# Earlier prefetch of the third window group's keys and query identity on the sync queue

A Trainium2 kernel in raw Bass, reviewed for correctness before it was run.

## The reference

~~~python
import numpy as np
import jax
import jax.numpy as jnp
def _softmax(x, axis=-1):
    return jax.nn.softmax(x, axis=axis)
def _gelu(x):
    return jax.nn.gelu(x, approximate=True)
def _silu(x):
    return jax.nn.silu(x)
def _sigmoid(x):
    return jax.nn.sigmoid(x)
def _layernorm(x, axis=-1, eps=1e-05):
    m = jnp.mean(x, axis=axis, keepdims=True)
    v = jnp.var(x, axis=axis, keepdims=True)
    return (x - m) / jnp.sqrt(v + eps)
def _scatter_add(tgt, idx, src, axis=0):
    return tgt.at[idx].add(src)
def _segment_sum(src, seg, n):
    return jax.ops.segment_sum(src, seg, n)
kernel_name = 'mk_conv_seq_d2_conv_nchw256_r4_0afe26'
def setup_inputs(seed: int=0):
    np.random.seed(seed)
    _w = jnp.asarray
    def _rec_inputs():
        import jax
        import jax.numpy as jnp
        _gk = jax.random.key(seed)
        x = -0.0003957 + 1 * jax.random.normal(jax.random.fold_in(_gk, 1), (16, 64, 56, 56), jnp.float32)
        return x
    x = _rec_inputs()
    def _L0_conv_setup():
        import jax, jax.numpy as jnp
        import numpy as np
        B, C, RES, WS, HEADS, GROUPS, MLP_DIM = (16, 64, 56, 7, 8, 16, 256)
        HEAD_DIM = C // HEADS
        N = WS * WS
        def _rel_index(ws):
            coords = np.stack(np.meshgrid(np.arange(ws), np.arange(ws), indexing='ij'), 0).reshape(2, -1)
            rel = (coords[:, :, None] - coords[:, None, :]).transpose(1, 2, 0) + ws - 1
            return jnp.asarray(rel[..., 0] * (2 * ws - 1) + rel[..., 1], jnp.int32)
        def _group_norm(x, w, b, groups, eps=1e-05):
            bn, c, h, ww = x.shape
            xg = x.reshape(bn, groups, c // groups, h, ww)
            m = xg.mean((2, 3, 4), keepdims=True)
            v = xg.var((2, 3, 4), keepdims=True)
            xg = (xg - m) * jax.lax.rsqrt(v + eps)
            return xg.reshape(bn, c, h, ww) * w[None, :, None, None] + b[None, :, None, None]
        def _window_cosine_attn(x, qkv_w, qkv_b, logit_scale, bias_table, rel_index, proj_w, proj_b):
            bn, c, hh, ww = x.shape
            nh, nw = (hh // WS, ww // WS)
            xw = x.reshape(bn, c, nh, WS, nw, WS).transpose(0, 2, 4, 3, 5, 1).reshape(bn * nh * nw, N, c)
            qkv = xw @ qkv_w.T + qkv_b
            qkv = qkv.reshape(-1, N, 3, HEADS, HEAD_DIM).transpose(2, 0, 3, 1, 4)
            q, k, v = (qkv[0], qkv[1], qkv[2])
            qn = q / jnp.clip(jnp.linalg.norm(q, axis=-1, keepdims=True), 1e-12)
            kn = k / jnp.clip(jnp.linalg.norm(k, axis=-1, keepdims=True), 1e-12)
            scale = jnp.exp(jnp.minimum(logit_scale, jnp.log(100.0)))[None, :, None, None]
            attn = jnp.einsum('bhnd,bhmd->bhnm', qn, kn) * scale
            bias = bias_table[rel_index].transpose(2, 0, 1)
            attn = jax.nn.softmax(attn + bias[None], axis=-1)
            out = jnp.einsum('bhnm,bhmd->bhnd', attn, v)
            out = out.transpose(0, 2, 1, 3).reshape(-1, N, c) @ proj_w.T + proj_b
            out = out.reshape(bn, nh, nw, WS, WS, c).transpose(0, 5, 1, 3, 2, 4).reshape(bn, c, hh, ww)
            return out
        key = jax.random.key(seed)
        ks = jax.random.split(key, 8)
        s = 0.02
        return {'x': jax.random.normal(ks[0], (B, C, RES, RES), jnp.float32), 'qkv_w': jax.random.normal(ks[1], (3 * C, C), jnp.float32) * s, 'qkv_b': jnp.zeros((3 * C,), jnp.float32), 'logit_scale': jnp.full((HEADS,), np.log(10.0), jnp.float32), 'bias_table': jax.random.normal(ks[2], ((2 * WS - 1) ** 2, HEADS), jnp.float32) * s, 'rel_index': _rel_index(WS), 'proj_w': jax.random.normal(ks[3], (C, C), jnp.float32) * s, 'proj_b': jnp.zeros((C,), jnp.float32), 'gn1_w': jnp.ones((C,), jnp.float32), 'gn1_b': jnp.zeros((C,), jnp.float32), 'gn2_w': jnp.ones((C,), jnp.float32), 'gn2_b': jnp.zeros((C,), jnp.float32), 'mlp_gn_w': jnp.ones((C,), jnp.float32), 'mlp_gn_b': jnp.zeros((C,), jnp.float32), 'mlp_w1': jax.random.normal(ks[4], (MLP_DIM, C), jnp.float32) * s, 'mlp_b1': jnp.zeros((MLP_DIM,), jnp.float32), 'mlp_w2': jax.random.normal(ks[5], (C, MLP_DIM), jnp.float32) * s, 'mlp_b2': jnp.zeros((C,), jnp.float32)}
    _L0_conv_all = _L0_conv_setup()
    _L0_conv_in = {k: v for k, v in _L0_conv_all.items() if k in ('qkv_w', 'qkv_b', 'logit_scale', 'bias_table', 'rel_index', 'proj_w', 'proj_b', 'gn1_w', 'gn1_b', 'gn2_w', 'gn2_b', 'mlp_gn_w', 'mlp_gn_b', 'mlp_w1', 'mlp_b1', 'mlp_w2', 'mlp_b2')}
    del _L0_conv_all
    def _L1_conv_setup():
        import jax, jax.numpy as jnp
        import numpy as np
        HEADS = 4
        key = jax.random.key(seed)
        k1, k2, k3 = jax.random.split(key, 3)
        b, c, h, w = (4, 64, 16, 16)
        x = jax.random.normal(k1, (b, c, h, w), dtype=jnp.float32)
        w_qkv = jax.random.normal(k2, (3 * c, c), dtype=jnp.float32) * c ** (-0.5)
        w_proj = jax.random.normal(k3, (c, c), dtype=jnp.float32) * c ** (-0.5)
        return {'x': x, 'w_qkv': w_qkv, 'w_proj': w_proj}
    _L1_conv_all = _L1_conv_setup()
    _L1_conv_in = {k: v for k, v in _L1_conv_all.items() if k in ('w_qkv', 'w_proj')}
    del _L1_conv_all
    return {'x': x, 'L0_conv_qkv_w': _L0_conv_in['qkv_w'], 'L0_conv_qkv_b': _L0_conv_in['qkv_b'], 'L0_conv_logit_scale': _L0_conv_in['logit_scale'], 'L0_conv_bias_table': _L0_conv_in['bias_table'], 'L0_conv_rel_index': _L0_conv_in['rel_index'], 'L0_conv_proj_w': _L0_conv_in['proj_w'], 'L0_conv_proj_b': _L0_conv_in['proj_b'], 'L0_conv_gn1_w': _L0_conv_in['gn1_w'], 'L0_conv_gn1_b': _L0_conv_in['gn1_b'], 'L0_conv_gn2_w': _L0_conv_in['gn2_w'], 'L0_conv_gn2_b': _L0_conv_in['gn2_b'], 'L0_conv_mlp_gn_w': _L0_conv_in['mlp_gn_w'], 'L0_conv_mlp_gn_b': _L0_conv_in['mlp_gn_b'], 'L0_conv_mlp_w1': _L0_conv_in['mlp_w1'], 'L0_conv_mlp_b1': _L0_conv_in['mlp_b1'], 'L0_conv_mlp_w2': _L0_conv_in['mlp_w2'], 'L0_conv_mlp_b2': _L0_conv_in['mlp_b2'], 'L1_conv_w_qkv': _L1_conv_in['w_qkv'], 'L1_conv_w_proj': _L1_conv_in['w_proj']}
def reference(x, L0_conv_qkv_w, L0_conv_qkv_b, L0_conv_logit_scale, L0_conv_bias_table, L0_conv_rel_index, L0_conv_proj_w, L0_conv_proj_b, L0_conv_gn1_w, L0_conv_gn1_b, L0_conv_gn2_w, L0_conv_gn2_b, L0_conv_mlp_gn_w, L0_conv_mlp_gn_b, L0_conv_mlp_w1, L0_conv_mlp_b1, L0_conv_mlp_w2, L0_conv_mlp_b2, L1_conv_w_qkv, L1_conv_w_proj):
    import jax
    import jax.numpy as jnp
    def _L0_conv_ref(x, qkv_w, qkv_b, logit_scale, bias_table, rel_index, proj_w, proj_b, gn1_w, gn1_b, gn2_w, gn2_b, mlp_gn_w, mlp_gn_b, mlp_w1, mlp_b1, mlp_w2, mlp_b2):
        import jax, jax.numpy as jnp
        import numpy as np
        B, C, RES, WS, HEADS, GROUPS, MLP_DIM = (16, 64, 56, 7, 8, 16, 256)
        HEAD_DIM = C // HEADS
        N = WS * WS
        def _rel_index(ws):
            coords = np.stack(np.meshgrid(np.arange(ws), np.arange(ws), indexing='ij'), 0).reshape(2, -1)
            rel = (coords[:, :, None] - coords[:, None, :]).transpose(1, 2, 0) + ws - 1
            return jnp.asarray(rel[..., 0] * (2 * ws - 1) + rel[..., 1], jnp.int32)
        def _group_norm(x, w, b, groups, eps=1e-05):
            bn, c, h, ww = x.shape
            xg = x.reshape(bn, groups, c // groups, h, ww)
            m = xg.mean((2, 3, 4), keepdims=True)
            v = xg.var((2, 3, 4), keepdims=True)
            xg = (xg - m) * jax.lax.rsqrt(v + eps)
            return xg.reshape(bn, c, h, ww) * w[None, :, None, None] + b[None, :, None, None]
        def _window_cosine_attn(x, qkv_w, qkv_b, logit_scale, bias_table, rel_index, proj_w, proj_b):
            bn, c, hh, ww = x.shape
            nh, nw = (hh // WS, ww // WS)
            xw = x.reshape(bn, c, nh, WS, nw, WS).transpose(0, 2, 4, 3, 5, 1).reshape(bn * nh * nw, N, c)
            qkv = xw @ qkv_w.T + qkv_b
            qkv = qkv.reshape(-1, N, 3, HEADS, HEAD_DIM).transpose(2, 0, 3, 1, 4)
            q, k, v = (qkv[0], qkv[1], qkv[2])
            qn = q / jnp.clip(jnp.linalg.norm(q, axis=-1, keepdims=True), 1e-12)
            kn = k / jnp.clip(jnp.linalg.norm(k, axis=-1, keepdims=True), 1e-12)
            scale = jnp.exp(jnp.minimum(logit_scale, jnp.log(100.0)))[None, :, None, None]
            attn = jnp.einsum('bhnd,bhmd->bhnm', qn, kn) * scale
            bias = bias_table[rel_index].transpose(2, 0, 1)
            attn = jax.nn.softmax(attn + bias[None], axis=-1)
            out = jnp.einsum('bhnm,bhmd->bhnd', attn, v)
            out = out.transpose(0, 2, 1, 3).reshape(-1, N, c) @ proj_w.T + proj_b
            out = out.reshape(bn, nh, nw, WS, WS, c).transpose(0, 5, 1, 3, 2, 4).reshape(bn, c, hh, ww)
            return out
        h = _window_cosine_attn(x, qkv_w, qkv_b, logit_scale, bias_table, rel_index, proj_w, proj_b)
        h = jax.nn.relu(_group_norm(x + h, gn1_w, gn1_b, GROUPS))
        m = _group_norm(h, mlp_gn_w, mlp_gn_b, GROUPS)
        m = jax.nn.relu(jnp.einsum('bchw,ec->behw', m, mlp_w1) + mlp_b1[None, :, None, None])
        m = jnp.einsum('behw,ce->bchw', m, mlp_w2) + mlp_b2[None, :, None, None]
        z = jax.nn.relu(_group_norm(h + m, gn2_w, gn2_b, GROUPS))
        return z
    def _L1_conv_ref(x, w_qkv, w_proj):
        import jax, jax.numpy as jnp
        import numpy as np
        HEADS = 4
        b, c, h, w = x.shape
        heads = HEADS
        d = c // heads
        scale = d ** (-0.5)
        n = h * w
        qkv = jnp.einsum('oc,bchw->bohw', w_qkv, x)
        q, k, v = jnp.split(qkv.reshape(b, 3 * c, n), 3, axis=1)
        q = q.reshape(b, heads, d, n)
        k = k.reshape(b, heads, d, n)
        v = v.reshape(b, heads, d, n)
        attn = jax.nn.softmax(jnp.einsum('bhdn,bhdm->bhnm', q, k) * scale, axis=-1)
        out = jnp.einsum('bhnm,bhdm->bhdn', attn, v).reshape(b, c, h, w)
        return jnp.einsum('oc,bchw->bohw', w_proj, out) + x
    def _gn(v, G=32, eps=1e-05):
        B_, C_, H_, W_ = v.shape
        g = v.reshape(B_, G, C_ // G, H_, W_)
        m = jnp.mean(g, axis=(2, 3, 4), keepdims=True)
        s = jnp.var(g, axis=(2, 3, 4), keepdims=True)
        return ((g - m) / jnp.sqrt(s + eps)).reshape(v.shape)
    def _ln_c(v, eps=1e-06):
        m = jnp.mean(v, axis=1, keepdims=True)
        s = jnp.var(v, axis=1, keepdims=True)
        return (v - m) / jnp.sqrt(s + eps)
    def _ln_t(v, eps=1e-05):
        m = jnp.mean(v, axis=-1, keepdims=True)
        s = jnp.var(v, axis=-1, keepdims=True)
        return (v - m) / jnp.sqrt(s + eps)
    def _to_tokens(v):
        B_, C_, H_, W_ = v.shape
        return v.reshape(B_, C_, H_ * W_).transpose(0, 2, 1)
    def _from_tokens(t, like):
        B_, C_, H_, W_ = like.shape
        return t.transpose(0, 2, 1).reshape(B_, C_, H_, W_)
    x = _L0_conv_ref(x, L0_conv_qkv_w, L0_conv_qkv_b, L0_conv_logit_scale, L0_conv_bias_table, L0_conv_rel_index, L0_conv_proj_w, L0_conv_proj_b, L0_conv_gn1_w, L0_conv_gn1_b, L0_conv_gn2_w, L0_conv_gn2_b, L0_conv_mlp_gn_w, L0_conv_mlp_gn_b, L0_conv_mlp_w1, L0_conv_mlp_b1, L0_conv_mlp_w2, L0_conv_mlp_b2)
    x = _L1_conv_ref(x, L1_conv_w_qkv, L1_conv_w_proj)
    return x
_drawn_inputs = setup_inputs
def setup_inputs(seed=0):
    import zlib
    import numpy as np
    out = dict(_drawn_inputs(seed))
    spreads = {'L0_conv_qkv_b': (0.0, 0.363),
     'L0_conv_logit_scale': (2.3025851249694824, 0.6),
     'L0_conv_proj_b': (0.0, 0.1),
     'L0_conv_gn1_w': (1.0, 0.2),
     'L0_conv_gn1_b': (0.0, 0.1),
     'L0_conv_gn2_w': (1.0, 0.2),
     'L0_conv_gn2_b': (0.0, 0.1),
     'L0_conv_mlp_gn_w': (1.0, 0.6),
     'L0_conv_mlp_gn_b': (0.0, 2.0),
     'L0_conv_mlp_b1': (0.0, 0.38),
     'L0_conv_mlp_b2': (0.0, 0.1)}
    factors = {'L0_conv_qkv_w': 3.373, 'L0_conv_bias_table': 64.0}
    for name, (base, spread) in spreads.items():
        noise = np.random.default_rng([zlib.crc32(name.encode()), seed]).standard_normal(out[name].shape)
        drawn = base * np.exp(spread * noise) if base else spread * noise
        out[name] = jnp.asarray(drawn.astype(out[name].dtype))
    for name, factor in factors.items():
        out[name] = (out[name] * factor).astype(out[name].dtype)
    return out
~~~

## The kernel before

This version passed the check below.

Parts that the change does not touch are left out, as marked.

~~~python
import concourse.bass as bass
from concourse import mybir
from contextlib import ExitStack
IMAGES, CH, RES, WIN = 16, 64, 56, 7
TOKENS = RES * RES
NWIN = (RES // WIN) ** 2
WTOK = WIN * WIN
GROUPS = RES // WIN
GTOK = TOKENS // GROUPS
H0, D0 = 8, 8
H1, D1 = 4, 16
HID = 256
TABLE = (2 * WIN - 1) ** 2
TILES = -(-TOKENS // 128)
PADTOK = TILES * 128
PAIR = 2 * GTOK
PIECES = 6
STACK = PIECES * D1
SHIFT = 3
EXP_UNITS = TILES * 2
STAGES = 2 * H1
HALF = TOKENS // 2
EARLY = 2
PV_LAG = 2
STAGE_TILES = ((0, -(-TILES // 2)), (-(-TILES // 2), TILES))
FIRST_QUADS = 2 * STAGE_TILES[0][1]
MAX_LEAD, MAX_RATE = 14, 2.04
FIRST_LAG = 3
ROOT_UNIT = 23
SHIFT_LAG = 6
def maxima_schedule():
    slots = []
    for stage in range(1, STAGES):
        count = 0
        for tile in range(*STAGE_TILES[stage % 2]):
            for chunk in range(GROUPS):
                slots.append((stage, tile, chunk))
                count += 1
                if count == (FIRST_LAG if stage == 1 else SHIFT_LAG):
                    slots.append((stage - 1, None, None))
    slots.append((STAGES - 1, None, None))
    return slots
MAXIMA = maxima_schedule()
SIDE_BANKS = [5 + k % 3 for k in range(22)]
RING = len(MAXIMA)
def maxima_before(unit):
    return min(RING, MAX_LEAD + int(MAX_RATE * unit))
LN100 = 4.605170185988092
def attention_mlp_kernel(nc, x, qkv0, qkv0_b, logit_scale, table, rel_index, proj0, proj0_b, gn1_w, gn1_b,
                         gn2_w, gn2_b, gnm_w, gnm_b, w1, b1, w2, b2, qkv1, proj1,
                         ident, head_sum, head_spread, group_mean, head_mask, query_ident, rows,
                         out, scratch_bias, scratch_att,
                         scratch_rden):
    f32, bf16, i32 = mybir.dt.float32, mybir.dt.bfloat16, mybir.dt.int32
    ALU, ACT, AX = mybir.AluOpType, mybir.ActivationFunctionType, mybir.AxisListType
    ctx = ExitStack()
    with ctx:
        def sb(name, shape, dt=f32):
            return ctx.enter_context(nc.sbuf_tensor(name, shape, dt))
        def sem(name):
            return ctx.enter_context(nc.semaphore(name))
        w_qk0 = sb("w_qk0", [CH, 128])
        w_v0 = sb("w_v0", [CH, CH])
        w_p0 = sb("w_p0", [128, CH])
        w_p0c = sb("w_p0c", [CH, CH])
        w_1 = sb("w_1", [CH, HID])
        w_2 = sb("w_2", [128, 2, CH])
        w_qk1 = sb("w_qk1", [CH, 128])
        w_v1 = sb("w_v1", [CH, CH])
        w_p1 = sb("w_p1", [CH, CH])
        vec = sb("vec", [128, 24])
        bqk0, pb0, bv0, b2c = vec[:, 0:1], vec[0:CH, 1:2], vec[0:CH, 2:3], vec[0:CH, 3:4]
        b1c = [vec[:, 4:5], vec[:, 5:6]]
        gn_w = [vec[0:CH, 6 + 2 * i:7 + 2 * i] for i in range(3)]
        gn_b = [vec[0:CH, 7 + 2 * i:8 + 2 * i] for i in range(3)]
        qkscale, rows_c = vec[:, 12:13], vec[:, 13:15]
        scale_raw, minus_half = vec[:, 15:16], vec[:, 16:17]
        pbias = vec[0:CH, 17:18]
        idf = sb("idf", [128, 128])
        idb = sb("idb", [128, 128], bf16)
        hsum = sb("hsum", [128, 32])
        spread = sb("spread", [128, 4, 128])
        gmean = sb("gmean", [CH, CH])
        vmask = sb("vmask", [2 * WTOK, 2 * D0])
        tab = sb("tab", [128, 2, H0])
        x_in = sb("x_in", [CH, TOKENS])
        x_w = sb("x_w", [CH, PADTOK])
        T2 = sb("T2", [128, TOKENS])
        T3 = sb("T3", [128, TOKENS])
        T4 = sb("T4", [128, PADTOK])
        z_w = sb("z_w", [CH, PADTOK])
        kmask = sb("kmask", [128, 2, H0, GTOK])
        SP_ = sb("SPx", [128, 4, PAIR])
        PV_ = sb("PVx", [128, 2, 4, 512])
        VB = sb("VB", [2 * WTOK, 2, 8, 4, 32])
        piece_l = sb("piece_l", [128, TOKENS], bf16)
        pieces = [T2[:, :].bitcast(bf16)[:, 0:TOKENS], T2[:, :].bitcast(bf16)[:, TOKENS:2 * TOKENS], piece_l[:, :]]
        QS = sb("QS", [128, H1, PADTOK], bf16)
        KS = sb("KS", [128, H1, PADTOK], bf16)
        small = sb("small", [128, 256])
        nmt = sb("nmt", [3 * TILES, 128], bf16)
        nmp = sb("nmp", [128, 3 * TILES], bf16)
        Sb = SP_[:, :, :].rearrange("p a n -> p (a n)").rearrange("p (b c n) -> p b c n", b=2, c=4)
        Sb = SP_[:, :, :].rearrange("p (b c) n -> p b (c n)", b=2)
        hid = SP_[:, :, :]
        E = SP_[:, :, :]
        PT = PV_
        v_all = PV_[:, :, :, :].rearrange("p a b n -> p (a b n)")[:, 0:H1 * TILES * 32]
        v_all = v_all.rearrange("p (h t c) -> p h t c", h=H1, t=TILES)
        x_tw = sb("x_tw", [CH, 2, 8, 2, WTOK])
        sp_flat = SP_[:, :, :].rearrange("p a n -> p (a n)")
        pv_flat = PV_[:, :, :, :].rearrange("p a b n -> p (a b n)")
        v_cols = H1 * TILES * 32
        o_st = pv_flat[:, v_cols:v_cols + 2 * GTOK].rearrange("p (a n) -> p a n", a=2)
        free_head = [QS[0:CH, h, 0:TOKENS].bitcast(f32) for h in range(3)]
        att = [T4[0:CH, 0:HALF], free_head[0]]
        inv_sums = [x_tw[:, :, :, :, :].rearrange("c s w a m -> c (s w a m)"), free_head[1]]
        result = [piece_l[0:CH, :].bitcast(f32), free_head[2]]
        nmx, den, rden = small[:, 0:32], small[:, 32:64], small[:, 64:96]
        stats = small[0:CH, 96:144].rearrange("p (c s) -> p c s", c=8)
        mv, gd, ge, gt, gp, gA, gB = (small[0:CH, 144 + 4 * i:146 + 4 * i] for i in range(7))
        mxp = small[:, 0:TILES * GROUPS]
        nm = small[:, 200:225]
        nr = small[:, 225:250]
        dcomp = small[:, 96:145]
        rdcomp = small[:, 145:194]
        PS = ctx.enter_context(nc.psum_tensor("PS", [128, 8, 512], f32))
        s_w, s_k = sem("weights_loaded"), sem("scale_loaded")
        s_i0, s_i1, s_i2, s_i3, s_i4, s_i5, s_i6 = (sem(f"setup{i}") for i in range(7))
        s_bd, s_bl = sem("bias_stored"), sem("bias_loaded")
        s_setup = sem("setup_chain")
        s_xin, s_xw, s_x2 = sem("x_loaded"), sem("x_by_windows"), sem("x_twice")
        s_qk, s_raw, s_sq, s_ssq, s_max, s_root, s_rn, s_xp, s_qn = (sem(n) for n in (
            "qk_product", "qk_biased", "qk_squares", "head_sums", "sums_bounded", "norms", "norms_inverted", "norms_spread",
            "qk_normalised"))
        s_km = [sem("kmask_even"), sem("kmask_odd")]
        s_id = [sem("queries_even"), sem("queries_odd")]
        s_S, s_sub, s_exp0, s_P, s_V, s_vb = (sem(n) for n in (
            "win_scores", "win_shifted", "win_exps", "win_probs", "win_v", "win_v_blocks"))
        s_T, s_PT, s_PV, s_at, s_pr, s_h1 = (sem(n) for n in (
            "win_transposed", "win_transposed_copied", "win_pv", "win_att", "win_proj", "residual1"))
        s_gq, s_gr, s_pq, s_pw, s_af = (sem(n) for n in (
            "gn_request", "gn_mean", "pow_request", "pow_done", "gn_affine"))
        s_h, s_mi, s_m1, s_hid, s_m2, s_h2, s_z = (sem(n) for n in (
            "h_ready", "mlp_in", "mlp1", "hidden", "mlp2", "residual2", "z_ready"))
        s_gqk, s_ph, s_r, s_pm, s_pl, s_gv, s_va, s_ones = (sem(n) for n in (
            "gqk", "piece_h", "rest", "piece_m", "piece_l", "gv", "v_all_ready", "ones_set"))
        s_st = [sem(f"stacks_loaded{h}") for h in range(H1)]
        s_qx, s_qu, s_mx, s_mu, s_nm, s_sh = (sem(n) for n in (
            "max_quad_filled", "max_quad_emptied", "max_slot_filled", "max_slot_emptied", "max_pieces", "shift_loaded"))
        s_vh, s_gs, s_ex, s_gpv, s_o, s_od = (sem(n) for n in (
            "v_head", "scores", "exps", "pv_done", "out_copied", "out_stored"))
        s_al, s_dl, s_dr, s_ds, s_rl, s_ao, s_fp, s_fin, s_out = (sem(n) for n in (
            "att_loaded", "den_loaded", "den_inverted", "rden_stored", "rden_loaded", "att_scaled",
            "final_proj", "final", "out_written"))
        s_out = [s_out, sem("out_written2")]
        s_cd, s_ch, s_cf = sem("dve_chain"), sem("dve_head_chain"), sem("dve_final_chain")
        CD = 60
        def att_bank(g):
            return SIDE_BANKS[10 + g] if g < 4 else 4 + g % 2
        def wait_apart(eng, semaphore, value):
            if not isinstance(value, int):
                value = eng.to_reg(value)
                eng.wait_ge(s_i1, 9)
            eng.wait_ge(semaphore, value)
        block = ctx.enter_context(nc.Block())
        NLOAD = 33
        @block.sync
        def _(sp):
            def load(dst, src, s=s_w):
                sp.dma_start(dst, src).then_inc(s, 16)
            col = lambda v: v.rearrange("(n o) -> n o", o=1)
            load(T3[:, 0:WTOK * WTOK].bitcast(i32), rel_index.rearrange("n m -> (n m)").partition_broadcast(128))
            load(tab[:, 0, :], table[0:128, :])
            load(tab[0:TABLE - 128, 1, :], table[128:TABLE, :])
            load(rows_c, rows)
            load(w_qk0[:], qkv0[:, 0:128])
            load(w_v0[:], qkv0[:, 128:192])
            sp.wait_ge(s_i0, 1)
            for p in range(4):
                load(w_p0[32 * p:32 * p + 16, :], proj0[16 * p:16 * p + 16, :])
            load(w_p0c[:], proj0)
            load(w_1[:], w1)
            load(w_2[:], w2.rearrange("(a p) c -> p a c", a=2))
            load(w_qk1[:], qkv1[:, 0:128])
            load(w_v1[:], qkv1[:, 128:192])
            load(w_p1[:], proj1)
            load(bqk0, col(qkv0_b[0:128]))
            load(bv0, col(qkv0_b[128:192]))
            load(pb0, col(proj0_b))
            load(b2c, col(b2))
            load(b1c[0], col(b1[0:128]))
            load(b1c[1], col(b1[128:256]))
            for i, (w_, b_) in enumerate(((gn1_w, gn1_b), (gnm_w, gnm_b), (gn2_w, gn2_b))):
                load(gn_w[i], col(w_))
                load(gn_b[i], col(b_))
            load(idf[:], ident)
            load(hsum[:], head_sum)
            load(spread[:], head_spread)
            load(gmean[:], group_mean)
            load(vmask[:], head_mask)
            for h in range(H0):
                load(scale_raw[CH + D0 * h:CH + D0 * h + D0, :],
                     logit_scale[h:h + 1].partition_broadcast(D0), s_k)
            sp.wait_ge(s_i4, 7)
            sp.dma_start(scratch_bias, T4[0:H0, 0:WTOK * WTOK]).then_inc(s_bd, 16)
            sp.wait_ge(s_bd, 16)
            sp.wait_ge(s_i1, 9)
            for slot in range(2):
                for w in range(8):
                    sp.dma_start(kmask[CH:CH + WTOK, slot, :, w * WTOK:(w + 1) * WTOK],
                                 scratch_bias.rearrange("h (n m) -> n h m", n=WTOK))\
                      .then_inc(s_out[slot] if w == 7 else s_bl, 16)
            sp.dma_start(x_in[:], x[0, :, :]).then_inc(s_xin, 16)
            def load_k(t, g):
                sp.wait_ge(s_qn, t * 8 + g + 1)
                for h in range(H0):
                    sp.dma_start(kmask[D0 * h:D0 * h + D0, g % 2, h, :],
                                 T4[CH + D0 * h:CH + D0 * h + D0, g * GTOK:(g + 1) * GTOK])\
                      .then_inc(s_km[g % 2], 16)
            def set_queries(t, g):
                sp.wait_ge(s_km[g % 2], t * 512 + (g // 2 + 1) * 128)
                sp.dma_start(T4[CH:CH + WTOK, g * GTOK:(g + 1) * GTOK], query_ident).then_inc(s_id[g % 2], 16)
            for g in range(2):
                load_k(0, g)
                set_queries(0, g)
            with sp.Fori(0, IMAGES) as b:
                sp.wait_ge(s_xw, b * 8 + 8)
                sp.dma_start(x_in[:], x[bass.ds((b + 1) % IMAGES, 1), :, :].rearrange("o c n -> (o c) n"))\
                  .then_inc(s_xin, 16)
                for g in range(2, GROUPS):
                    sp.wait_ge(s_S, b * 8 + g - 1)
                    load_k(b, g)
                    set_queries(b, g)
                sp.wait_ge(s_pl, b * 4 + 4)
                sp.wait_ge(s_pm, b * 4 + 4)
                sp.wait_ge(s_out[1], b * 16 + 16)
                for h in range(H1):
                    for dst, base, order in ((QS, 0, (0, 0, 1, 1, 0, 2)), (KS, CH, (0, 1, 0, 1, 2, 0))):
                        for j, pc in enumerate(order):
                            sp.dma_start(dst[D1 * j:D1 * j + D1, h, 0:TOKENS],
                                         pieces[pc][base + D1 * h:base + D1 * h + D1, :]).then_inc(s_st[h], 16)
                def shift_rows(stage):
                    t0, t1 = STAGE_TILES[stage % 2]
                    sp.wait_ge(s_mu, b * RING + MAXIMA.index((stage, None, None)) + 1)
                    for pc in range(3):
                        sp.dma_start(QS[STACK + pc:STACK + pc + 1, stage // 2, t0 * 128:t1 * 128]
                                     .rearrange("p (t n) -> p t n", n=128),
                                     nmt[(t1 - t0) * pc:(t1 - t0) * (pc + 1), :]).then_inc(s_sh, 16)
                def store_half(stage):
                    h, half = stage // 2, stage % 2
                    sp.wait_ge(s_o, b * STAGES + stage + 1)
                    for j in range(4):
                        sl = slice(j * GTOK, (j + 1) * GTOK)
                        sp.dma_start(scratch_att[half, h, :, sl], o_st[32 * j:32 * j + D1 + 1, half, :])\
                          .then_inc(s_od, 16)
                    wait_apart(sp, s_od, (b * STAGES + stage + 1) * 64)
                def invert_sums(half):
                    sp.dma_start(dcomp, scratch_att[half, :, D1, :].rearrange("h (a n) -> h a n", a=32))\
                      .then_inc(s_dl, 16)
                    sp.dma_start(att[half], scratch_att[half, :, 0:D1, :]).then_inc(s_al, 16)
                    sp.wait_ge(s_dr, b * 2 + half + 1)
                    sp.dma_start(scratch_rden[half, :, :].rearrange("h (a n) -> (h a) n", a=32), rdcomp)\
                      .then_inc(s_ds, 16)
                    sp.wait_ge(s_ds, b * 32 + half * 16 + 16)
                    for h in range(H1):
                        sp.dma_start(inv_sums[half][D1 * h:D1 * h + D1, :],
                                     scratch_rden[half, h, :].partition_broadcast(D1)).then_inc(s_rl, 16)
                def write_out(half):
                    sp.wait_ge(s_fin, b * 8 + 4 * half + 5)
                    sp.dma_start(out[bass.ds(b, 1), :, half * HALF:(half + 1) * HALF]
                                 .rearrange("o c n -> (o c) n"), result[half]).then_inc(s_out[half], 16)
                shift_rows(0)
                for stage in range(STAGES):
                    if stage + 1 < STAGES:
                        shift_rows(stage + 1)
                    store_half(stage)
                    if stage == STAGES - 2:
                        invert_sums(0)
                        write_out(0)
                        for g in range(2):
                            load_k(b + 1, g)
                            set_queries(b + 1, g)
                invert_sums(1)
                write_out(1)
            sp.wait_ge(s_out[0], 16 * IMAGES + 16)
            sp.wait_ge(s_out[1], 16 * IMAGES + 16)
            for i in range(2):
                sp.wait_ge(s_id[i], 64 * IMAGES + 16)
        @block.gpsimd
        def _(pl):
            nc.gpsimd.memset(w_p0[:], 0.0).then_inc(s_i0, 1)
            nc.gpsimd.memset(x_w[:], 0.0).then_inc(s_i1, 1)
            nc.gpsimd.memset(kmask[:], 0.0).then_inc(s_i1, 1)
            nc.gpsimd.memset(VB[:], 0.0).then_inc(s_i1, 1)
            nc.gpsimd.memset(z_w[:, TOKENS:PADTOK], 0.0).then_inc(s_i1, 1)
            nc.gpsimd.memset(T4[:, TOKENS:PADTOK], 0.0).then_inc(s_i1, 1)
            nc.gpsimd.memset(QS[:], 0.0).then_inc(s_i1, 1)
            nc.gpsimd.memset(KS[:], 0.0).then_inc(s_i1, 1)
            pl.wait_ge(s_i1, 7)
            nc.gpsimd.memset(KS[STACK:STACK + SHIFT, :, 0:TOKENS], 1.0).then_inc(s_i1, 1)
            pl.wait_ge(s_i1, 8)
            nc.gpsimd.memset(minus_half, -0.5).then_inc(s_i1, 1)
            def reorder(n):
                for g in range(GROUPS):
                    src = x_in[:, g * GTOK:(g + 1) * GTOK].rearrange("c (i w j) -> c w i j", i=WIN, j=WIN)
                    dst = x_w[:, g * GTOK:(g + 1) * GTOK].rearrange("c (w i j) -> c w i j", i=WIN, j=WIN)
                    nc.gpsimd.tensor_copy(dst, src).then_inc(s_xw, 1)
            pl.wait_ge(s_xin, 16)
            reorder(0)
            def twice(g):
                src = x_w[:, g * GTOK:(g + 1) * GTOK].rearrange("c (w m) -> c w m", m=WTOK)
                nc.gpsimd.tensor_copy(x_tw[:, g % 2, :, :, :], src.unsqueeze(2).broadcast_to([CH, 8, 2, WTOK]))\
                  .then_inc(s_x2, 1)
            def first_twice(t):
                wait_apart(pl, s_qn, t * 8 + 8)
                wait_apart(pl, s_xw, t * 8 + 8)
                for g in range(2):
                    twice(g)
            first_twice(0)
            with pl.Fori(0, IMAGES) as b:
                for g in range(2, GROUPS):
                    wait_apart(pl, s_V, b * 8 + g - 1)
                    twice(g)
                for i in range(3):
                    pl.wait_ge(s_pq, b * 3 + i + 1)
                    nc.gpsimd.tensor_tensor(gp[:, 0:1], gt[:, 0:1], minus_half[0:CH, :], ALU.pow).then_inc(s_pw, 1)
                wait_apart(pl, s_PV, b * 8 + 8)
                nc.gpsimd.memset(v_all[:, :, :, D1:32], 1.0).then_inc(s_ones, 1)
                wait_apart(pl, s_ones, b * 2 + 1)
                nc.gpsimd.memset(v_all[TOKENS % 128:128, :, TILES - 1, D1:32], 0.0).then_inc(s_ones, 1)
                pl.wait_ge(s_xin, b * 16 + 32)
                wait_apart(pl, s_h1, b * 8 + 8)
                reorder(b + 1)
                first_twice(b + 1)
        @block.scalar
        def _(act):
            def pair(t, c):
                return t[:, c * PAIR:(c + 1) * PAIR].rearrange("p (a n) -> p a n", a=2)
            act.wait_ge(s_i5, 1)
            nc.scalar.activation(qkscale[CH:128, :], scale_raw[CH:128, :], ACT.Exp).then_inc(s_i6, 1)
            act.wait_ge(s_w, 16 * NLOAD)
            def norms(t):
                act.wait_ge(s_max, t * 2 + 2)
                nc.scalar.activation(T3[:, 0:2 * GTOK], T3[:, 0:2 * GTOK], ACT.Sqrt).then_inc(s_root, 1)
            def window_exps(t, g):
                act.wait_ge(s_sub, t * 8 + g + 1)
                nc.scalar.activation(Sb[:, g % 2, :], Sb[:, g % 2, :], ACT.Exp).then_inc(s_exp0, 1)
            def copy_transposed(t, g):
                for half in range(2):
                    act.wait_ge(s_T, t * 16 + 2 * g + half + 1)
                    if g >= 2:
                        act.wait_ge(s_PV, t * 8 + g - 1)
                    nc.scalar.activation(PT[0:2 * WTOK, g % 2, 2 * half:2 * half + 2, :],
                                         PS[0:2 * WTOK, 4:6, :], ACT.Copy).then_inc(s_PT, 1)
            def copy_attention(t, g):
                act.wait_ge(s_PV, t * 8 + g + 1)
                nc.scalar.activation(T2[:, g * GTOK:(g + 1) * GTOK], PS[:, 7, 0:GTOK], ACT.Copy).then_inc(s_at, 1)
            def first_groups(t):
                window_exps(t, 0)
                copy_transposed(t, 0)
                window_exps(t, 1)
                copy_attention(t, 0)
            norms(0)
            first_groups(0)
            with act.Fori(0, IMAGES) as b:
                for g in range(2, GROUPS + 1):
                    copy_transposed(b, g - 1)
                    if g < GROUPS:
                        window_exps(b, g)
                    copy_attention(b, g - 1)
                for src, dst, fn, s, i in ((T3, T3, ACT.Relu, s_h, 0), (T3, T2, ACT.Identity, s_mi, 1)):
                    act.wait_ge(s_af, b * 3 + i + 1)
                    for a in range(2):
                        nc.scalar.activation(dst[0:CH, a * HALF:(a + 1) * HALF], src[0:CH, a * HALF:(a + 1) * HALF],
                                             fn, bias=gB[:, 0:1], scale=gA[:, 0:1]).then_inc(s, 1)
                for c in range(GROUPS):
                    act.wait_ge(s_m1, b * 8 + c + 1)
                    if c >= 2:
                        act.wait_ge(s_m2, b * 8 + c - 1)
                    for e in range(2):
                        nc.scalar.activation(hid[:, 2 * (c % 2) + e, 0:GTOK], PS[:, 2 * (c % 2) + e, 0:GTOK],
                                             ACT.Relu, bias=b1c[e]).then_inc(s_hid, 1)
                act.wait_ge(s_af, b * 3 + 3)
                for a in range(2):
                    nc.scalar.activation(z_w[:, a * HALF:(a + 1) * HALF], T3[0:CH, a * HALF:(a + 1) * HALF],
                                         ACT.Relu, bias=gB[:, 0:1], scale=gA[:, 0:1]).then_inc(s_z, 1)
                for c in range(5):
                    if c < 4:
                        act.wait_ge(s_gqk, b * 4 + c + 1)
                        nc.scalar.activation(pair(pieces[0], c), PS[:, 2 * c:2 * c + 2, 0:GTOK], ACT.Copy)\
                          .then_inc(s_ph, 1)
                    if c >= 1:
                        act.wait_ge(s_r, b * 4 + c)
                        nc.scalar.activation(pair(pieces[1], c - 1), pair(T3, c - 1), ACT.Copy).then_inc(s_pm, 1)
                for u in range(STAGES * EXP_UNITS):
                    act.wait_ge(s_gs, b * STAGES * EXP_UNITS + u + 1)
                    if u >= 4:
                        act.wait_ge(s_gpv, b * STAGES * EXP_UNITS + u - 3)
                    nc.scalar.activation(E[:, u % 4, :].rearrange("p (a n) -> p a n", a=2),
                                         PS[:, 2 * (u % 2):2 * (u % 2) + 2, 0:GTOK], ACT.Exp,
                                         scale=D1 ** -0.5).then_inc(s_ex, 1)
                    if u == (STAGES - 1) * EXP_UNITS + ROOT_UNIT:
                        norms(b + 1)
                first_groups(b + 1)
        @block.vector
        def _(dve):
            def pair(t, c):
                return t[:, c * PAIR:(c + 1) * PAIR].rearrange("p (a n) -> p a n", a=2)
            dve.wait_ge(s_w, 16 * NLOAD)
            dve.wait_ge(s_k, 16 * H0)
            nc.vector.tensor_scalar(scale_raw[CH:128, :], scale_raw[CH:128, :], LN100, None, ALU.min).then_inc(s_i5, 1)
            nc.vector.memset(qkscale[0:CH, :], 1.0).then_inc(s_setup, 1)
            nc.vector.tensor_copy(idb[:], idf[:]).then_inc(s_setup, 1)
            rel = T3[:, 0:WTOK * WTOK].bitcast(i32)
            hot = [T2[:, 0:WTOK * WTOK], SP_[:, :, :].rearrange("p a n -> p (a n)")[:, 0:WTOK * WTOK]]
            for r in range(2):
                nc.vector.tensor_scalar(hot[r], rel, rows_c[:, r:r + 1], None, ALU.is_equal).then_inc(s_i2, 1)
            NB = WTOK * WTOK // 7
            for c in range(7):
                dve.wait_ge(s_i3, c + 1)
                nc.vector.tensor_copy(T4[0:H0, c * NB:(c + 1) * NB], PS[0:H0, c, 0:NB]).then_inc(s_i4, 1)
            dve.wait_ge(s_i3, 8)
            nc.vector.tensor_tensor(pbias, PS[0:CH, 7, 0:1], pb0, ALU.add).then_inc(s_fin, 1)
            dve.wait_ge(s_setup, 2)
            dve.wait_ge(s_fin, 1)
            dve.wait_ge(s_i6, 1)
            dve.wait_ge(s_i1, 9)
            dve.wait_ge(s_bd, 16)
            for half in range(2):
                dve.wait_ge(s_out[half], 16)
            nc.vector.memset(PS[96:128, 3, 0:GTOK], 0.0).then_inc(s_setup, 1)
            def square_qk(t, g):
                sl = slice(g * GTOK, (g + 1) * GTOK)
                dve.wait_ge(s_qk, t * 8 + g + 1)
                nc.vector.tensor_scalar(T2[:, sl], PS[:, SIDE_BANKS[g], 0:GTOK], bqk0, None, ALU.add)\
                  .then_inc(s_raw, 1)
                dve.wait_ge(s_raw, t * 8 + g + 1)
                nc.vector.tensor_tensor(T3[:, sl], T2[:, sl], T2[:, sl], ALU.mult).then_inc(s_sq, 1)
            def bound_sums(t):
                for r in range(2):
                    dve.wait_ge(s_ssq, t * 2 + r + 1)
                    nc.vector.tensor_scalar(T3[:, r * GTOK:(r + 1) * GTOK], PS[:, SIDE_BANKS[8 + r], 0:GTOK],
                                            1e-24, None, ALU.max).then_inc(s_max, 1)
            def invert_norms(t):
                dve.wait_ge(s_root, t + 1)
                for r in range(2):
                    sl = slice(r * GTOK, (r + 1) * GTOK)
                    nc.vector.reciprocal(T3[:, sl], T3[:, sl]).then_inc(s_rn, 1)
            def normalise_qk(t):
                for g in range(GROUPS):
                    sl = slice(g * GTOK, (g + 1) * GTOK)
                    dve.wait_ge(s_xp, t * 8 + g + 1)
                    nc.vector.scalar_tensor_tensor(out=T4[:, sl], in0=T2[:, sl], scalar=qkscale,
                                                   in1=PS[:, SIDE_BANKS[14 + g], 0:GTOK],
                                                   op0=ALU.mult, op1=ALU.mult).then_inc(s_qn, 1)
            def shift(t, g, link):
                scores = PS[:, 0:4, 0:GTOK].rearrange("p a (h m) -> p a h m", m=WTOK)
                nmx4 = nmx.rearrange("p (a h) -> p a h", a=4)
                dve.wait_ge(s_S, t * 8 + g + 1)
                link(nc.vector.tensor_reduce(nmx4, scores, op=ALU.max, axis=AX.X, negate=True))
                if g >= 2:
                    dve.wait_ge(s_T, t * 16 + 2 * (g - 1))
                nc.vector.tensor_tensor(Sb[:, g % 2, :].rearrange("p (a h m) -> p a h m", a=4, m=WTOK), scores,
                                        nmx4.unsqueeze(3).broadcast_to([128, 4, H0, WTOK]), ALU.add)\
                  .then_inc(s_sub, 1)
            def v_blocks(t, g):
                dve.wait_ge(s_V, t * 8 + g + 1)
                if g >= 2:
                    dve.wait_ge(s_PV, t * 8 + g - 1)
                nc.vector.tensor_tensor(VB[:, g % 2, :, :, 0:2 * D0].rearrange("p w q c -> p (w q) c"),
                                        PS[0:2 * WTOK, 6, :].rearrange("p (a c) -> p a c", c=2 * D0),
                                        vmask[:].unsqueeze(1).broadcast_to([2 * WTOK, 32, 2 * D0]), ALU.mult)\
                  .then_inc(s_vb, 1)
            def normalise(t, g, link):
                S3 = Sb[:, g % 2, :].rearrange("p (a m) -> p a m", m=WTOK)
                dve.wait_ge(s_exp0, t * 8 + g + 1)
                link(nc.vector.reduce_sum(den, S3, axis=AX.X))
                link(nc.vector.reciprocal(rden, den))
                nc.vector.tensor_tensor(S3, S3, rden.unsqueeze(2).broadcast_to([128, 32, WTOK]), ALU.mult)\
                  .then_inc(s_P, 1)
            first_n = [0]
            def first_link(ins):
                first_n[0] += 1
                ins.then_inc(s_cd, 1)
# ... lines 486 to 660 left out
        def _(pe):
# ... lines 662 to 665 left out
            NB = WTOK * WTOK // 7
# ... lines 667 to 696 left out
            def scores(t, g):
# ... lines 698 to 702 left out
                for w in range(8):
                    q0, m = g * GTOK + w * WTOK, (64, WTOK)[w == 7]
                    last = mm(PS[64 * (w % 2):64 * (w % 2) + m, w // 2, 0:GTOK], T4[0:CH + WTOK, q0:q0 + m],
                              kmask[0:CH + WTOK, g % 2, :, w * WTOK:(w + 1) * WTOK], start=True, stop=True)
                last.then_inc(s_S, 1)
            def values(t, g):
                if g >= 1:
# ... lines 710 to 908 left out
def constants():
# ... lines 910 to 913 left out
    return {
# ... lines 915 to 920 left out
        "query_ident": np.tile(np.eye(WTOK, dtype=np.float32), (1, RES // WIN)),
        "rows": np.stack([np.arange(128), np.arange(128) + 128], 1).astype(np.float32),
    }
_ORDER = ["x", "qkv_w", "qkv_b", "logit_scale", "bias_table", "rel_index", "proj_w", "proj_b", "gn1_w", "gn1_b",
          "gn2_w", "gn2_b", "mlp_gn_w", "mlp_gn_b", "mlp_w1", "mlp_b1", "mlp_w2", "mlp_b2"]
_TRANSPOSED = {"qkv_w", "proj_w", "mlp_w1", "mlp_w2"}
def kernel(**inputs):
# ... lines 928 to 939 left out
    for name, a in given.items():
        a = np.ascontiguousarray(a)
        arrays["in_" + name] = a
        args.append(nc.dram_tensor("in_" + name, a.shape, mybir.dt.from_np(a.dtype), kind="ExternalInput").ap())
    f32 = mybir.dt.float32
    args.append(nc.dram_tensor("out_0", [IMAGES, CH, TOKENS], f32, kind="ExternalOutput").ap())
    for name, shape in (("scratch_bias", [H0, WTOK * WTOK]), ("scratch_att", [2, H1, D1 + 1, HALF]),
                        ("scratch_rden", [2, H1, HALF])):
        args.append(nc.dram_tensor(name, shape, f32, kind="Internal").ap())
# ... lines 949 to 953 left out
~~~

## The change

The sync engine feeds the window-attention keys through a two-slot `kmask` buffer and places the query identity rows in `T4`. Group 2 of an image used to be fetched at the top of the loop trip, behind the previous image's last output store and the next `x` load. The change wraps the fetch in `next_k` and issues group 2 once before the loop, then at the end of each trip for the next image, ahead of `write_out(1)`. The tensor engine should then find group 2 ready sooner, and the in-loop fetch starts at group 3.

~~~diff
--- before.py
+++ after.py
@@ -220,19 +220,22 @@
                       .then_inc(s_km[g % 2], 16)
             def set_queries(t, g):
                 sp.wait_ge(s_km[g % 2], t * 512 + (g // 2 + 1) * 128)
                 sp.dma_start(T4[CH:CH + WTOK, g * GTOK:(g + 1) * GTOK], query_ident).then_inc(s_id[g % 2], 16)
+            def next_k(t, g):
+                sp.wait_ge(s_S, t * 8 + g - 1)
+                load_k(t, g)
+                set_queries(t, g)
             for g in range(2):
                 load_k(0, g)
                 set_queries(0, g)
+            next_k(0, 2)
             with sp.Fori(0, IMAGES) as b:
                 sp.wait_ge(s_xw, b * 8 + 8)
                 sp.dma_start(x_in[:], x[bass.ds((b + 1) % IMAGES, 1), :, :].rearrange("o c n -> (o c) n"))\
                   .then_inc(s_xin, 16)
-                for g in range(2, GROUPS):
-                    sp.wait_ge(s_S, b * 8 + g - 1)
-                    load_k(b, g)
-                    set_queries(b, g)
+                for g in range(3, GROUPS):
+                    next_k(b, g)
                 sp.wait_ge(s_pl, b * 4 + 4)
                 sp.wait_ge(s_pm, b * 4 + 4)
                 sp.wait_ge(s_out[1], b * 16 + 16)
                 for h in range(H1):
@@ -281,8 +284,9 @@
                         for g in range(2):
                             load_k(b + 1, g)
                             set_queries(b + 1, g)
                 invert_sums(1)
+                next_k(b + 1, 2)
                 write_out(1)
             sp.wait_ge(s_out[0], 16 * IMAGES + 16)
             sp.wait_ge(s_out[1], 16 * IMAGES + 16)
             for i in range(2):
~~~

## The check

The check is the build for the chip, then a run in the instruction-level simulator with its race detector on. The run must end, and the outputs must be finite and agree with the reference within bounds. The ways it can end:

A. it passes
B. a data race: two accesses to the same memory (SBUF, PSUM or DRAM) that nothing orders, a PSUM bank conflict among them
C. a semaphore race: a wait that different increments can meet, or an increment or clear that is not ordered with a wait and can change what the wait sees
D. deadlock or hang: instructions wait on each other for ever, whether the build finds the cycle, the simulator stops, or the run times out
E. NaN or inf turns up in an output or on the way
F. wrong values: finite, but they differ from the reference by more than the check allows
G. a read of memory that was never written or still holds another tile's data, or an access out of bounds
H. the build refuses the kernel: no space, an operand or instruction that the hardware rules do not allow, or a check of the builder such as low-precision accumulation
I. the chip stops the program with an error

## The review, before the run

Only the sync engine's order changes. Each group that `next_k` fetches keeps its three waits: `s_S` for the slot, `s_qn` for the source and `s_km` before the identity overwrite.

**`kmask` slot 0.** `scores(t, 0)` on the tensor engine reads it and `load_k(t, 2)` rewrites it. `sp.wait_ge(s_S, t * 8 + g - 1)` with t=b+1, g=2 asks for 8(b+1)+1. Scores add one per group and eight per image, so this is exactly the completion of group 0 of the next image. Before the loop it asks for 1. The rewrite is ordered after the read. The earlier fill of this slot is ordered too, because `set_queries(b+1, 0)` waited for 512(b+1)+128.

**`T4`, columns 784 to 1175.** `normalise_qk(b+1)` writes them and the load waits for `s_qn` at 8(b+1)+3, the third group. `set_queries` then overwrites partitions 64 to 112 after `s_km[0]` reaches 512(b+1)+256, which is two groups of eight DMAs at 16 each. Scores of groups 0 and 1 read columns below 784: in group 1, window 6 ends at 750 and window 7 at 784. `att[0]` shares `T4` only on partitions 0 to 63, and half 0 was finished before `load_k(b+1, 0)`.

**Other late traffic of image b.** `att[1]`, `inv_sums[1]` and `result[1]` are views of `QS`. `inv_sums[0]` is `x_tw` and `result[0]` is `piece_l`. None of them touches `kmask` or the upper half of `T4`.

**Deadlock.** `next_k(b+1, 2)` now blocks `write_out(1)` until scores (b+1, 0) are done. The scalar engine runs `first_groups(b + 1)` inside trip b, so the tensor engine must produce groups 0 and 1 of the next image in that trip, the last trip included (value 129). Group 0's keys and identity are issued at stage 6, and `invert_sums(1)` is issued before the new wait. The final projection of half 1 therefore has its inputs from sync. In the loop, the visible consumer of `s_out[1]` is sync itself, before the next stack loads.

The next `x` load now starts later, but it feeds only `reorder(b+2)`. Before the loop, `s_S >= 1` depends only on prologue work, which the scalar prologue `first_groups(0)` already required.

**Counts per trip.** Seven-image-relative groups are not lost: groups 3 to 7 of b, then 0, 1 and 2 of b+1, make four fills per parity. That gives 512 on each `s_km` and 64 on each `s_id`. Group 4 still waits for 8b+3 and group 3 for 8b+2, so no slot is skipped or filled twice.

**Shared semaphore.** The DMA page of the Trainium skill warns that two DMAs in flight on one semaphore can satisfy a wait early. Here group 2's identity DMA follows `s_S` of group 0. Those scores read group 0's identity rows, so they need its `s_id[0]` wait; that wait line is not shown, but the earlier version relied on the same chain.

**The end, least trusted.** The fetch for image 16, group 2 takes `s_id[0]` to 64·16+32 = 1056, while the drain still asks for `64 * IMAGES + 16` = 1040. The eight key DMAs are drained by `s_km` at 8448; the last identity DMA has no wait. It writes `T4` columns that nobody reads afterwards. The wait for 1040 was already met before that DMA was issued, so no wait changes its meaning. `write_out(1)` is issued after it and is waited for, which probably covers it in time. Only a strict rule against unfinished DMAs at exit would object.

**Build and numerics.** The waits use the same expression forms as before, with no new buffer and no arithmetic change. The extra fetch reads rows already normalised for image 16.

Chances: A 0.85, B 0.03, C 0.05, D 0.04, E 0.00, F 0.01, G 0.01, H 0.01, I 0.00.

Forecast: A

## The result

The version failed with a semaphore race.

~~~text
SemaphoreRace: The program ends on core 0 but no engine of the core is ordered after these semaphore increments. Wait for each on core 0 before the program ends (a plain Pool drain also waits for Pool's own DMAs):
  semaphore $126 queries_even: SP (I-670) (incremented it to 1056)
~~~

## The repair

A later version passed the same check. Against the failing version:

~~~diff
--- before.py
+++ after.py
@@ -284,19 +284,19 @@
                         for g in range(2):
                             load_k(b + 1, g)
                             set_queries(b + 1, g)
                 invert_sums(1)
                 next_k(b + 1, 2)
                 write_out(1)
             sp.wait_ge(s_out[0], 16 * IMAGES + 16)
             sp.wait_ge(s_out[1], 16 * IMAGES + 16)
             for i in range(2):
-                sp.wait_ge(s_id[i], 64 * IMAGES + 16)
+                sp.wait_ge(s_id[i], 64 * IMAGES + (32, 16)[i])
         @block.gpsimd
         def _(pl):
             nc.gpsimd.memset(w_p0[:], 0.0).then_inc(s_i0, 1)
             nc.gpsimd.memset(x_w[:], 0.0).then_inc(s_i1, 1)
             nc.gpsimd.memset(kmask[:], 0.0).then_inc(s_i1, 1)
             nc.gpsimd.memset(VB[:], 0.0).then_inc(s_i1, 1)
             nc.gpsimd.memset(z_w[:, TOKENS:PADTOK], 0.0).then_inc(s_i1, 1)
             nc.gpsimd.memset(T4[:, TOKENS:PADTOK], 0.0).then_inc(s_i1, 1)
             nc.gpsimd.memset(QS[:], 0.0).then_inc(s_i1, 1)
~~~

## Why

**The fault.** The change added one identity DMA on the even semaphore and left the exit wait at the old total. `set_queries` ends in `.then_inc(s_id[g % 2], 16)`, so groups 0, 2, 4 and 6 raise `s_id[0]`, and groups 1, 3, 5 and 7 raise `s_id[1]`.

In the kernel before the change, `s_id[0]` counts like this:

- The prologue issues group 0, for 16.
- Each trip issues groups 2, 4 and 6 of image b and group 0 of image b+1, for 64.
- Sixteen trips give 16 + 1024 = 1040.

That is the value the exit loop asks for: `sp.wait_ge(s_id[i], 64 * IMAGES + 16)`.

After the change:

- The prologue also runs `next_k(0, 2)`, so it gives 32.
- Each trip issues groups 4 and 6 of image b, then group 0 and, through `next_k(b + 1, 2)`, group 2 of image b+1. That is still 64.
- Sixteen trips give 32 + 1024 = 1056.

`s_id[1]` is unchanged. It gets 16 from group 1 in the prologue and 64 a trip from groups 3, 5, 7 and the next image's 1, which makes 1040.

**How the message comes about.** In the trip with b = 15, `next_k(b + 1, 2)` issues the identity DMA for group 2 of image 16, an image that does not exist. It is the 66th DMA on `s_id[0]`, and 66 · 16 = 1056, the value in the tool's line `semaphore $126 queries_even: SP (I-670) (incremented it to 1056)`. The exit wait for 1040 is satisfied by the first 65 DMAs and says nothing of the 66th.

None of the other late waits is on that increment. `s_out[1]` counts one setup load and the output stores, which are different DMAs. The `s_km` wait inside `set_queries` comes before the identity DMA is issued. The program therefore ends with that increment ordered before nothing, which is what the tool reports.

The eight key DMAs of the same extra fetch are not reported. `set_queries(16, 2)` waits for `s_km[0]` at 8192 + 256 = 8448, and that is their full total: 256 from the prologue and 512 in each of sixteen trips.

**The repair.** It changes one line, to `sp.wait_ge(s_id[i], 64 * IMAGES + (32, 16)[i])`. For i = 0 this asks for 1056, and for i = 1 it still asks for 1040. The sync engine now waits for the completion of the last DMA on each semaphore, so this cures the fault and does not merely silence the check: the DMA has finished writing `T4` before the program ends.

The early fetch itself is not at fault. `next_k`, its two call sites outside the in-loop fetch, and the loop `range(3, GROUPS)` all stay in the repaired version, which passed. That run also shows that the wait for image 16's group 0 scores before `write_out(1)` does not deadlock.

**What is not settled.** The failing run stopped on the race, so it shows nothing of that version's output comparison. The repaired version passes the comparison with the same data path. No run shows whether the early fetch saves time.

## On a chip

Within this run the outputs should be safe, because the code waits for both output stores and nothing shown reads group 2 of image 16 from `T4`. The danger is at exit: nothing waits for the last DMA's own increment of `queries_even` before the program ends, and the DMA page of the Trainium skill asks that a DMA semaphore be 0 at its first use, so a late increment could disturb whatever uses that semaphore next. That harm is inferred from the page and the code; no chip run is shown. Whether the increment could really be late is open: by the same page an SDMA engine's semaphore write lands only after that engine's earlier writes, so the 64-row store of `write_out(1)`, issued later on the same queue, may cover it in practice.

## The review in hindsight

The review found the exact place and numbers, then forecast A with only 0.05 on C. It wrote that the fetch "takes `s_id[0]` to 64·16+32 = 1056, while the drain still asks for `64 * IMAGES + 16` = 1040" and that "the last identity DMA has no wait", which is the tool's message.

The step that went wrong is the dismissal: "which probably covers it in time. Only a strict rule against unfinished DMAs at exit would object." Two things were assumed there.

The first is that waiting for a later DMA covers an earlier one. The DMA page of the Trainium skill says that completion is not first-in, first-out per issuing engine and that the ordering an author has is the DMA's own completion semaphore, so a wait on `s_out[1]` is no substitute for one on `s_id[0]`, and the tool did not accept it as one.

The second is that the check has no such rule. The code suggested otherwise: the loop `for i in range(2): sp.wait_ge(s_id[i], 64 * IMAGES + 16)` waits for the final identity DMAs, which belong to an image that does not exist, and before the change its value was the exact total for both semaphores. A drain that had matched exactly and now fell 16 short was the fault itself.

The remark that the 1040 wait was already met "so no wait changes its meaning" pointed the wrong way: an exit wait satisfied without the last DMA is one that no longer does its job.

## What to carry to other kernels

When a prefetch is moved from the top of a loop trip to the end of the previous one, the count per trip stays the same but, if the last trip still issues the prefetch, the total grows by the prologue copy. Recount the total of every semaphore the prefetch raises, separately for each parity, and compare it with the waits after the loop. An exit wait below the total, with no other wait on that semaphore that reaches the total, can leave the last DMA's increment unordered even if nobody reads its data, and the race detector then rejects that. A wait on a different, later DMA of the same queue need not stand in for it.
